# A change to a kernel

A Trainium2 kernel in raw Bass. Each change is traced through the code before it is run; then its result is given, and at the end why.

## The inputs

From the reference program:

~~~python
kernel_name = 'mk_gps_d2_gnn_r8_571f91'
~~~

The reference program's inputs, by name, type and shape:

~~~text
x: float32 [6250, 256]
src: int32 [206250]
dst: int32 [206250]
L0_gnn_Wq: float32 [256, 256]
L0_gnn_bq: float32 [256]
L0_gnn_Wk: float32 [256, 256]
L0_gnn_bk: float32 [256]
L0_gnn_Wv: float32 [256, 256]
L0_gnn_bv: float32 [256]
L0_gnn_Wo: float32 [256, 256]
L0_gnn_bo: float32 [256]
L0_mix_W_qkv: float32 [256, 768]
L0_mix_b_qkv: float32 [768]
L0_mix_W_out: float32 [256, 256]
L0_mix_b_out: float32 [256]
L0_ffn_W1: float32 [256, 1024]
L0_ffn_b1: float32 [1024]
L0_ffn_Wg: float32 [1024, 8]
L0_ffn_bg: float32 [8]
L0_ffn_Wd: float32 [8, 1024, 256]
L0_ffn_bd: float32 [8, 256]
L1_gnn_W_left: float32 [512, 256]
L1_gnn_b_left: float32 [256]
L1_gnn_W_right: float32 [256, 256]
L1_mix_Wq: float32 [256, 256]
L1_mix_bq: float32 [256]
L1_mix_Wk: float32 [256, 256]
L1_mix_bk: float32 [256]
L1_mix_Wv: float32 [256, 256]
L1_mix_bv: float32 [256]
L1_mix_Wfc: float32 [256, 256]
L1_mix_bfc: float32 [256]
L1_ffn_W_gat: float32 [256, 16]
L1_ffn_att_src: float32 [4, 4]
L1_ffn_att_dst: float32 [4, 4]
L1_ffn_b_gat: float32 [16]
L1_ffn_ln_gamma: float32 [16]
L1_ffn_ln_beta: float32 [16]
L1_ffn_W1: float32 [4, 256, 512]
L1_ffn_b1: float32 [4, 512]
L1_ffn_W2: float32 [4, 512, 256]
L1_ffn_b2: float32 [4, 256]
L1_ffn_edge_index: int32 [2, 131072]
~~~

## The kernel

This version passes the check below. Parts that the changes do not touch are left out, as marked.

~~~python
from contextlib import ExitStack
import numpy as np
import concourse.bass as bass
from concourse import mybir
ALU = mybir.AluOpType
ACT = mybir.ActivationFunctionType
F32 = mybir.dt.float32
BF16 = mybir.dt.bfloat16
I32 = mybir.dt.int32
AX = mybir.AxisListType
P = 128
N = 6250
C = 256
NT = 50
# ... lines 15 to 25 left out
def after_dma(eng, sem, t, per=1):
    wait_reg(eng, sem, (t + 1 + PRIME) * (16 * per))
def loaded(eng, sem, t, s, per=1, slots=2):
    wait_reg(eng, sem, (t - s) * (16 * per // slots) + 16 * per)
class Chain:
    def __init__(self, eng, sem, per):
        self.eng, self.sem, self.per = eng, sem, per
# ... lines 33 to 66 left out
def semaphores(nc, c, before="", after=""):
    held = []
    def sem(name):
        held.append(nc.alloc_semaphore(before + name + after))
        return held[-1]
# ... lines 72 to 80 left out
def row_of(ap):
    return ap.rearrange("(a n) -> a n", a=1)
def prime(sp, sems, dma_sems=()):
# ... lines 84 to 93 left out
        sem = semaphores(nc, c)
# ... lines 95 to 141 left out
BLK = 13
LA = 1612
NBA = LA // BLK
HEADS = 8
DK = C // HEADS
NSUP = 806
STEP = 2 * P
NSTEP = 856
SC = 7
NSP = SC * P
CS = 8
CT = 2 * CS
NCH = NSTEP // CS
TW = 3 * P + 1
D33 = DK + 1
VW = HEADS * D33
KW = C + VW
class LaneLists:
# ... lines 160 to 164 left out
        sb = lambda name, shape, dt=F32: c.enter_context(nc.sbuf_tensor("l_" + name, shape, dt))
# ... lines 166 to 173 left out
        self.same_done, self.kept = sem("l_same_done"), sem("l_kept")
# ... lines 175 to 182 left out
    def keep(self, sp):
        sp.wait_ge(self.in_done, 64)
        sp.wait_ge(self.same_done, 1)
        sp.dma_start(self.k.SRCL, self.k.srci[:]).then_inc(self.kept, 16)
        sp.dma_start(self.k.SAMEL, self.k.same[:]).then_inc(self.kept, 16)
        sp.wait_ge(self.kept, 32)
# ... lines 189 to 191 left out
    def dve_start(self, dve):
        k, dstf = self.k, self.dstf
        link = self.link = Chain(dve, self.dve_done, None)
# ... lines 195 to 202 left out
        dve.tensor_tensor(k.same[:, 1:LA], dstf[:, 1:LA], dstf[:, 0:LA - 1], ALU.is_equal).then_inc(self.same_done, 1)
# ... lines 204 to 225 left out
def project_nodes(nc, k, w):
    W3 = 6 * C
    with ExitStack() as c:
        sb = lambda name, shape, dt=F32: c.enter_context(nc.sbuf_tensor(name, shape, dt))
        sem = semaphores(nc, c)
# ... lines 231 to 268 left out
        q2_done, acc_done = sem("q2_done"), sem("acc_done")
# ... lines 270 to 273 left out
        tiles = [var_ready, rstd_ready, xn_done, xT_ps, xT_sb, proj_done, evac_done, mean_done, sq_done,
# ... lines 275 to 301 left out
        def _(sp):
# ... lines 303 to 307 left out
            for tile, src, o, n in [(braw, w["L0_gnn_bq"], 0, C), (braw, w["L0_gnn_bk"], C, C), (braw, w["L0_gnn_bv"], 2 * C, C),
                                    (bcat, w["L0_mix_b_qkv"], 3 * C, 3 * C)]:
                sp.dma_start(tile[:, o:o + n], src.partition_broadcast(P)).then_inc(w_in, 16)
# ... lines 311 to 339 left out
        def _(dve):
# ... lines 341 to 388 left out
            dve.tensor_copy(bcat[:, 0:3 * C].rearrange("p (g h d) -> p g h d", g=3, h=HEADS), by_head(braw[:])).then_inc(w_turned, 1)
# ... lines 390 to 398 left out
            dve.tensor_scalar(cn[:], cr[:], 1e-12, float(np.sqrt(N)), ALU.max, ALU.mult).then_inc(fin, 1)
# ... lines 400 to 406 left out
        def _(act):
            step = Chain(act, act_step, 2)
            def head(t, s):
                after(act, xT_ps, t)
                after(act, proj_done, t - 1)
                act.activation(xT[:], psT[:], ACT.Copy).then_inc(xT_sb, 1)
# ... lines 413 to 426 left out
        def _(pe):
# ... lines 428 to 442 left out
            def tail(t, s, fill):
# ... lines 444 to 451 left out
                last.then_inc(acc_done, 1)
# ... lines 453 to 464 left out
def rank_nodes(nc, k, cnt, nt, length, start, pos_i, inc_i, tag):
    with ExitStack() as c:
        sb = lambda name, shape, dt=F32: c.enter_context(nc.sbuf_tensor(name + tag, shape, dt))
        sem = semaphores(nc, c, after=tag)
# ... lines 469 to 473 left out
        psA = c.enter_context(nc.psum_tensor("psA" + tag, [P, 512], F32))
        psB = c.enter_context(nc.psum_tensor("psB" + tag, [P, 512], F32))
        summed, step = sem("summed"), sem("rank_step")
# ... lines 477 to 505 left out
def at(eng, sem, c, per, i):
    v = c * per + i + 1
    if not isinstance(v, int) or v > 0:
        wait_reg(eng, sem, v)
def plan_steps(nc, k, w):
    with ExitStack() as c:
        sb = lambda name, shape, dt=F32: c.enter_context(nc.sbuf_tensor("p_" + name, shape, dt))
        sem = semaphores(nc, c, before="p_")
# ... lines 514 to 521 left out
        a_i, bsc_i = sb("a_i", [P, SC], I32), sb("bsc_i", [P, SC], I32)
        bsr, first = sb("bsr", [1, NSP]), sb("first", [1, NSP])
        ls, ld = sb("ls", [P, SC, STEP], I32), sb("ld", [P, SC, STEP], I32)
        lsf, ldf, rel = (sb(x, [P, SC, STEP]) for x in ("lsf", "ldf", "rel"))
# ... lines 526 to 528 left out
        flg = sb("flg", [P, SC, 2, 4])
        turned = sb("turned", [P, NSP, 2])
        turned_i = sb("turned_i", [P, NSP, 2], I32)
        psA = c.enter_context(nc.psum_tensor("p_psA", [P, 512], F32))
# ... lines 533 to 540 stand in the diff
        TT = 2 * NSP
        def on_steps(ap):
            return ap.rearrange("(c p) -> p c", p=P)
        def on_tiles(ap):
            return ap.rearrange("(c p g) -> p c g", p=P, g=2)
        @block.sync
        def _(sp):
# ... lines 548 to 550 left out
            sp.dma_start(row_of(k.SRCP[EA:NSUP * STEP]), pad[:, 0, :]).then_inc(copied, 16)
            sp.dma_start(row_of(k.DSTP[EA:NSUP * STEP]), pad[:, 1, :]).then_inc(copied, 16)
            sp.dma_start(row_of(k.DLAST[0:1]), none[:]).then_inc(ends_out, 16)
            sp.dma_start(row_of(k.DFIRST[TT:TT + 1]), none[:]).then_inc(ends_out, 16)
            sp.wait_ge(b_done, 2)
            sp.dma_start(on_steps(k.STEPB), bsc[:], allow_slow_non_contiguous=True).then_inc(steps_out, 16)
            sp.dma_start(on_steps(k.STEPI), bsc_i[:], allow_slow_non_contiguous=True).then_inc(steps_out, 16)
            sp.wait_ge(steps_out, 32)
            sp.dma_start(bsr[:], row_of(k.STEPB)).then_inc(steps_in, 16)
            sp.dma_start(k.step_i[:], row_of(k.STEPI)).then_inc(steps_in, 16)
            sp.wait_ge(ends_done, 2)
            sp.dma_start(on_tiles(k.DFIRST[0:TT]), df[:], allow_slow_non_contiguous=True).then_inc(ends_out, 16)
            sp.dma_start(on_tiles(k.DLAST[1:TT + 1]), dz[:], allow_slow_non_contiguous=True).then_inc(ends_out, 16)
# ... lines 564 to 571 stand in the diff
            sp.wait_ge(flags_done, 1)
            sp.dma_start(k.FLG.rearrange("(c p g) f -> p c (g f)", p=P, g=2), flg[:].rearrange("p c g f -> p c (g f)")).then_inc(kept, 16)
# ... lines 574 to 580 stand in the diff
            pool.memset(pad[:, 1, :], N).then_inc(padded, 1)
            pool.memset(none[:], -7.0).then_inc(padded, 1)
            pool.iota(sidx_i[:], [[P, SC]], 0, 1).then_inc(padded, 1)
            pool.memset(T3[:, :, 0:1], -BIG).then_inc(padded, 1)
# ... lines 585 to 587 left out
            for lst, tab in ((ld, k.DSTP), (ls, k.SRCP)):
                for j in range(SC):
                    pool.indirect_dma_start(lst[:, j, :], None, tab.rearrange("(a b) -> a b", b=STEP),
                                            bass.IndirectOffsetOnAxis(ap=a_i[:, j:j + 1], axis=0)).then_inc(gathered, 16)
        @block.tensor
        def _(pe):
            pe.matmul(psA[:, 0:NT], k.ones[:], k.cnt[:], start=True, stop=True).then_inc(summed, 1)
            for r in range(2):
                pe.wait_ge(lists_done, 1 + 2 * r)
                if r:
                    pe.wait_ge(turn_sb, 1)
                for i in range(2 * SC):
                    table = rel if r == 0 else lsf
# ... lines 601 to 603 left out
        def _(dve):
# ... lines 605 to 624 left out
            link(dve.tensor_tensor(cmp[:], sidx[:].unsqueeze(2).to_broadcast([P, SC, NT]),
                                   TI[:].unsqueeze(1).to_broadcast([P, SC, NT]), ALU.is_ge))
            link(dve.tensor_reduce(bs[:], cmp[:], AX.X, ALU.add))
            link(dve.tensor_tensor(cmp[:], cmp[:], dl[:].unsqueeze(1).to_broadcast([P, SC, NT]), ALU.mult))
            link(dve.tensor_reduce(xs[:], cmp[:], AX.X, ALU.add))
            link(dve.tensor_tensor(a[:], sidx[:], xs[:], ALU.subtract))
            dve.tensor_scalar(a_i[:], a[:], float(NSUP - 1), None, ALU.min).then_inc(a_done, 1)
            dve.tensor_scalar(bsc[:], bs[:], float(NT - 1), None, ALU.min).then_inc(b_done, 1)
            dve.wait_ge(b_done, 1)
# ... lines 634 to 641 stand in the diff
            dve.tensor_copy(df[:].rearrange("p c g -> p (c g)"), d[:, :, 0]).then_inc(ends_done, 1)
            dve.tensor_copy(dz[:].rearrange("p c g -> p (c g)"), d[:, :, P - 1]).then_inc(ends_done, 1)
            for j in range(SC):
                last = dve.tensor_scalar(rel[:, j, :], ldf[:, j, :], b128[:, j:j + 1], None, ALU.subtract)
            last.then_inc(lists_done, 1)
            dve.wait_ge(lists_done, 1)
# ... lines 648 to 651 left out
            dve.tensor_scalar(T3[:, :, P + 1:TW], T3[:, :, P + 1:TW], -BIG, None, ALU.mult).then_inc(lists_done, 1)
            dve.tensor_copy(lsf[:], ls[:]).then_inc(lists_done, 1)
# ... lines 654 to 664 left out
            dve.tensor_scalar(flg[:, :, :, 3], both[:], -1.0, None, ALU.add).then_inc(flags_done, 1)
# ... lines 666 to 674 left out
def window_masks(nc, k):
    with ExitStack() as c:
        sb = lambda name, shape, dt=F32: c.enter_context(nc.sbuf_tensor("wm_" + name, shape, dt))
        sem = semaphores(nc, c, before="wm_")
# ... lines 679 to 681 left out
        made, step = sem("made"), sem("step")
        block = c.enter_context(nc.Block())
        @block.gpsimd
        def _(pool):
            pool.iota(col_i[:], [[1, P]], 0, 0).then_inc(made, 1)
            pool.iota(part_i[:], [[1, 1]], 0, 1).then_inc(made, 1)
        @block.vector
        def _(dve):
            link = Chain(dve, step, None)
            link.start_once()
            dve.wait_ge(made, 2)
            link(dve.tensor_scalar(low_i[:], part_i[:], HEADS - 1, None, ALU.bitwise_and))
            link(dve.tensor_scalar(part_i[:], part_i[:], 3, None, ALU.logical_shift_right))
            link(dve.tensor_scalar(col_i[:], col_i[:], HEADS - 1, None, ALU.bitwise_and))
            link(dve.tensor_copy(low[:], low_i[:]))
            link(dve.tensor_copy(high[:], part_i[:]))
            link(dve.tensor_copy(colh[:], col_i[:]))
            link(dve.tensor_scalar(k.selh[:], k.iota[:, 0:HEADS], low[:, 0:1], None, ALU.is_equal))
            link(dve.tensor_scalar(k.maskj[:], k.iota[:, 0:CT], high[:, 0:1], None, ALU.is_equal))
            link(dve.tensor_scalar(k.selT[:], colh[0:HEADS, :], k.part[0:HEADS, 0:1], None, ALU.is_equal))
# ... lines 702 to 708 stand in the diff
        kv = sb("kv", [P, 2, CT, KW])
        oht = sb("oht", [P, 2, CT * P])
        oh = k.hold[:, 0:2 * CT * P].rearrange("p (s t n) -> p s t n", s=2, t=CT)
        t3 = k.hold[:, 2 * CT * P:2 * CT * P + 2 * TW].rearrange("p (s f) -> p s f", s=2)
# ... lines 713 to 719 stand in the diff
        R, E = (sb(n, [P, P]) for n in ("R", "E"))
        rhs1 = sb("rhs1", [P, 2, CT])
        xs, ys, rhs2 = sb("xs", [HEADS, CT + 1]), sb("ys", [HEADS, CT + 1]), sb("rhs2", [HEADS, 2, CT])
        junk, inr = sb("junk", [P, 2, CT]), sb("inr", [P, 2])
        fd, fx, gm, ohrow = sb("fd", [HEADS, 1]), sb("fx", [HEADS, 1]), sb("gm", [HEADS, HEADS]), sb("ohrow", [HEADS, P])
        psQ = c.enter_context(nc.psum_tensor("e_psQ", [P, 2, 4, C], F32))
        psA = c.enter_context(nc.psum_tensor("e_psA", [P, 2, 512], F32))
        psX = c.enter_context(nc.psum_tensor("e_psX", [P, 512], F32))
# ... lines 728 to 742 stand in the diff
        def chunks(eng, body):
            body(0, 0)
            body(1, 1)
            with eng.Fori(1, (NCH - 3) // 2) as j:
# ... lines 747 to 749 left out
                body(i, i % 2)
        def first_of(i):
            return isinstance(i, int) and i == 0
        def last_of(i):
# ... lines 754 to 763 stand in the diff
            def ahead(i, s):
                at(sp, q_ps, i - 2, 4, 3)
                sp.dma_start(oht[:, s, :], k.REL.rearrange("s e -> (s e)")[bass.ds(i * CT * P, CT * P)].partition_broadcast(P))\
# ... lines 767 to 781 stand in the diff
            def body(i, s):
                if inside(i + 2):
                    ahead(i + 2, s)
                if inside(i + 1):
                    behind(i + 1, 1 - s)
# ... lines 787 to 792 stand in the diff
                loaded(pool, idx_in[s], i, s)
                for g in range(4):
                    at(pool, agg_ps, i - 2, CS, 2 * g + 1)
                    for t in range(4 * g, 4 * g + 4):
                        pool.indirect_dma_start(kv[:, s, t, :], None, k.KV,
                                                bass.IndirectOffsetOnAxis(ap=idx[:, s, t:t + 1], axis=0)).then_inc(kv_in[s][g], 16)
# ... lines 799 to 833 stand in the diff
                                     acc[:, bass.ds(b[t // 2 % 4] + 1, 1), 0:C].rearrange("p a n -> p (a n)"), start=True, stop=True)
                last.then_inc(q_ps, 1)
            def turn_scores(i):
# ... lines 837 to 853 stand in the diff
                expand(0, 0, g, b)
            turn_scores(0)
            b = windows(mybir.EngineType.PE, CS, 4)
            expand(1, 1, 0, b)
            expand(1, 1, 1, b)
            def body(i, s):
                more = inside(i + 1)
# ... lines 861 to 877 stand in the diff
                at(pe, pv_done, i - 1, 4, 3)
                pe.transpose(psP[:, 0:P], E[:], k.ident[:]).then_inc(p_ps, 1)
                if inside(i + 2):
                    b = windows(mybir.EngineType.PE, i * CS + 2 * CS, 4)
                    expand(i + 2, s, 0, b)
# ... lines 883 to 896 stand in the diff
            dve.memset(xs[:], -BIG).then_inc(set_done, 1)
            dve.memset(ys[:], -BIG).then_inc(set_done, 1)
            dve.wait_ge(set_done, 2)
            link = Chain(dve, x_step, LINKS)
            def score(i, s, g):
                tiles = slice(4 * g, 4 * g + 4)
                loaded(dve, kv_in[s][g], i, s, per=4)
                at(dve, q_ps, i, 4, g)
                dve.tensor_tensor(kv[:, s, tiles, 0:C], psQ[:, g % 2], kv[:, s, tiles, 0:C], ALU.mult).then_inc(mul_done, 1)
                at(dve, mul_done, i, 4, g)
                dve.tensor_reduce(S[:, tiles, :], kv[:, s, tiles, 0:C].rearrange("p t (h d) -> p t h d", h=HEADS), AX.X, ALU.add)\
                    .then_inc(s_done, 1)
            def scans(i, s):
# ... lines 910 to 913 left out
                dve.tensor_tensor(rhs1[:], k.maskj[:].unsqueeze(1).to_broadcast([P, 2, CT]),
                                  FL[:, P - 1:P + 1].unsqueeze(2).to_broadcast([P, 2, CT]), ALU.mult).then_inc(x1_done, 1)
            def carries(i, s):
# ... lines 917 to 921 left out
                dve.tensor_tensor(rhs2[:, 1, :], ys[:, 1:CT + 1], flg[:, s, 1:CT + 1, 0], ALU.add).then_inc(x2_done, 1)
# ... lines 923 to 939 left out
            def weigh(i, s, g):
                tiles = slice(4 * g, 4 * g + 4)
                v = kv[:, s, tiles, C:KW].rearrange("p t (h d) -> p t h d", h=HEADS)
                if g == 0:
                    at(dve, p_ps, i, 1, 0)
                p = psP[:, 4 * g * HEADS:(4 * g + 4) * HEADS].rearrange("p (t h) -> p t h", h=HEADS)\
                    .unsqueeze(3).to_broadcast([P, 4, HEADS, D33])
                dve.tensor_tensor(v, p, v, ALU.mult).then_inc(pv_done, 1)
            def correct(i, b):
                at(dve, fac_ps, i, 1, 0)
# ... lines 950 to 991 stand in the diff
                weigh(i, s, 0)
                correct(i, b)
# ... lines 994 to 1007 stand in the diff
    with ExitStack() as c:
        sb = lambda name, shape, dt=F32: c.enter_context(nc.sbuf_tensor(name + tag, shape, dt))
        sem = semaphores(nc, c, after=tag)
# ... lines 1011 to 1017 left out
        ends_in, step, exp_done, spread, turned, joined, stored, pool_set = (sem("j_" + n) for n in (
# ... lines 1019 to 1023 left out
        def _(sp):
            sp.dma_start(ends[:], table.rearrange("(p i) f -> p i f", i=length)[:, length - 1, :]).then_inc(ends_in, 16)
# ... lines 1026 to 1037 left out
        def _(dve):
            link = Chain(dve, step, None)
            link.start_once()
            dve.tensor_scalar(diag[:], k.ident[:], last_node, None, ALU.mult).then_inc(diag_done, 1)
# ... lines 1042 to 1046 left out
            for h in range(heads):
                if H:
                    m = D1 * H + h
                    dve.tensor_scalar(diag[:], k.ident[:], ends[:, m:m + 1], None, ALU.mult).then_inc(diag_done, 1)
# ... lines 1051 to 1055 left out
                    dve.wait_ge(exp_done, h + 1)
# ... lines 1057 to 1067 left out
        def _(act):
            if H:
                for h in range(H):
                    act.wait_ge(x_done, h + 1)
                    act.activation(X[:], X[:], ACT.Exp, scale=scale).then_inc(exp_done, 1)
        @block.tensor
        def _(pe):
            pe.wait_ge(diag_done, 1)
            pe.matmul(ps[:, 0:P], k.ones[:], diag[:], start=True, stop=True).then_inc(spread, 1)
            for h in range(heads):
                if H:
                    pe.wait_ge(diag_done, h + 2)
                    pe.matmul(ps[:, 0:P], k.ones[:], diag[:], start=True, stop=True).then_inc(spread, 1)
                pe.wait_ge(wm_done, h + 1)
                pe.transpose(psW[:, 0:P], X[:], k.ident[:]).then_inc(turned, 1)
# ... lines 1083 to 1088 left out
TG = EG // P
HG = 64
LG = EG // P + HG
HE = 4
SB = 8
class GatCount:
# ... lines 1095 to 1098 left out
        sb = lambda name, shape, dt=F32: c.enter_context(nc.sbuf_tensor("c_" + name, shape, dt))
# ... lines 1100 to 1127 left out
    def dve_start(self, dve):
        k, nat, nat_i, tmp_i = self.k, self.nat, self.nat_i, self.tmp_i
        link = self.link = Chain(dve, self.setup, None)
        link.start_once()
        dve.wait_ge(self.nat_in, 32)
        dve.tensor_scalar(nat[:, 0, :], nat_i[:, 0, :], float(N - 1), None, ALU.min).then_inc(self.nat_done, 1)
# ... lines 1134 to 1153 left out
def attention_output(nc, k, w):
    with ExitStack() as c:
        sb = lambda name, shape, dt=F32: c.enter_context(nc.sbuf_tensor("b_" + name, shape, dt))
        sem = semaphores(nc, c, before="b_")
        wo, wout = sb("wo", [P, KC, C]), sb("wout", [P, KC, C])
        bias, bias2 = sb("bias", [P, C]), sb("bias2", [P, C])
# ... lines 1160 to 1169 left out
        step, z_done, att_done, ps_T, sb_T, ps_O, xb_done, out_done = (sem(n) for n in (
            "step", "z_done", "att_done", "ps_T", "sb_T", "ps_O", "xb_done", "out_done"))
        count = GatCount(nc, k, w, c, sem)
# ... lines 1173 to 1175 left out
        def _(sp):
# ... lines 1177 to 1180 left out
            sp.dma_start(bias[:], w["L0_mix_b_out"].partition_broadcast(P)).then_inc(w_in, 16)
            sp.dma_start(bias2[:], w["L0_gnn_bo"].partition_broadcast(P)).then_inc(w_in, 16)
# ... lines 1183 to 1194 left out
        def _(dve):
            link = Chain(dve, step, None)
            link.start_once()
            def attend(t, s):
# ... lines 1199 to 1201 left out
                dve.tensor_tensor(att[:, s, :].rearrange("p (d h) -> p h d", h=HEADS), v, r, ALU.mult).then_inc(att_done, 1)
            def finish(t, s, first=False):
# ... lines 1204 to 1207 left out
                dve.tensor_tensor(xo[:, s, :], xt[:, s, :], bias[:], ALU.add).then_inc(xb_done, 1)
# ... lines 1209 to 1233 left out
        def _(act):
            def body(t, s):
                after(act, ps_T, t)
                after(act, ps_O, t - 2)
                act.activation(aT[:, s], psT[:, 0:6], ACT.Copy).then_inc(sb_T, 1)
# ... lines 1239 to 1267 left out
        sb = lambda name, shape, dt=F32: c.enter_context(nc.sbuf_tensor("o_" + name, shape, dt))
# ... lines 1269 to 1271 left out
        self.oht = sb("oht", [P, 2, SB, P])
# ... lines 1273 to 1316 left out
        link = Chain(dve, self.setup, None)
# ... lines 1318 to 1411 left out
GT = 5
# ... lines 1413 to 1417 left out
def routed_ffn(nc, k, w, second, x_in_dram, x_out_dram):
    EX = 4 if second else 8
# ... lines 1420 to 1422 left out
    with ExitStack() as c:
        sb = lambda name, shape, dt=F32: c.enter_context(nc.sbuf_tensor(name + tag, shape, dt))
        sem = semaphores(nc, c, after=tag)
# ... lines 1426 to 1436 left out
        if not second:
            wg, bg = sb("wg", [P, MH, EX]), sb("bg", [P, EX])
            L, X8, oh, cand = (sb(n, [P, GT, EX]) for n in ("L", "X8", "oh", "cand"))
# ... lines 1440 to 1534 left out
        def _(dve):
# ... lines 1536 to 1580 left out
            def body(g, s, more):
# ... lines 1582 to 1586 left out
                for i in range(GT):
                    acc = xg[:, s, i, :]
# ... lines 1589 to 1616 left out
        def _(act):
            act.wait_ge(w_in, 16 * (16 if second else 20))
            def body(g, s, more):
# ... lines 1620 to 1625 left out
                for m in range(MH):
                    if sort and m in breaks:
                        sort.act_step(act, *slot(g, breaks.index(m)))
                    for h in range(2):
                        after_step(act, hp_done, g, HS, 2 * m + h)
                        act.activation(H[:, m, h * HALF:(h + 1) * HALF], psH[:, h, 0:HALF], ACT.Gelu,
                                       bias=b1[:, m:m + 1]).then_inc(h_done, 1)
# ... lines 1633 to 1694 left out
def normed_nodes(nc, k, w):
    CA = C + 1
    with ExitStack() as c:
        sb = lambda name, shape, dt=F32: c.enter_context(nc.sbuf_tensor("n_" + name, shape, dt))
        sem = semaphores(nc, c, before="n_")
# ... lines 1700 to 1706 left out
        set_done, var_ready, rstd_ready, xn_done, xm_done, acc_done, stored, ln_step, fin = (sem(n) for n in (
# ... lines 1708 to 1778 left out
def fold_second_layer(nc, k, w):
    CA = C + 1
    with ExitStack() as c:
        sb = lambda name, shape, dt=F32: c.enter_context(nc.sbuf_tensor("g_" + name, shape, dt))
        sem = semaphores(nc, c, before="g_")
# ... lines 1784 to 1799 left out
        w_in, iota_done, step, turned, turned_sb, mm, mm_sb = (sem(n) for n in (
# ... lines 1801 to 1893 left out
SLE = 4
def edge_sums(nc, k):
    with ExitStack() as c:
        sb = lambda name, shape, dt=F32: c.enter_context(nc.sbuf_tensor("s_" + name, shape, dt))
        sem = semaphores(nc, c, before="s_")
        idx = sb("idx", [P, SLE, BLK], I32)
# ... lines 1900 to 1902 left out
        idx_in = [sem(f"idx_in{s}") for s in range(SLE)]
        x_in = [sem(f"x_in{s}") for s in range(SLE)]
        stored = [sem(f"stored{s}") for s in range(SLE)]
        step, sums_done, set_done, carried = sem("step"), sem("sums_done"), sem("set_done"), sem("carried")
# ... lines 1907 to 1964 left out
def second_layer_nodes(nc, k, w):
    with ExitStack() as c:
        sb = lambda name, shape, dt=F32: c.enter_context(nc.sbuf_tensor("m_" + name, shape, dt))
        sem = semaphores(nc, c, before="m_")
        idx = sb("idx", [P, 2, 2], I32)
# ... lines 1970 to 1987 left out
        stored_x, stored_g, ln_step, step = sem("stored_x"), sem("stored_g"), sem("ln_step"), sem("step")
# ... lines 1989 to 2007 left out
        def _(pool):
            def gather(t, s):
                after(pool, idx_done, t)
                after(pool, hn_done, t - 2)
                for i, tab in enumerate((k.PS, k.INS)):
                    pool.indirect_dma_start(r[:, s, i, :], None, tab,
                                            bass.IndirectOffsetOnAxis(ap=idx[:, s, i:i + 1], axis=0)).then_inc(r_in[s], 16)
# ... lines 2015 to 2019 left out
        def _(dve):
# ... lines 2021 to 2026 left out
            def index(t, s):
# ... lines 2028 to 2030 left out
                dve.tensor_copy(idx[:, s, 1:2], k.inc_i[:, bass.ds(t, 1)]).then_inc(idx_done, 1)
            def body(t, s):
# ... lines 2033 to 2037 left out
                dve.tensor_scalar(hn[:], rsum[:], rc[:, bass.ds(t, 1)], None, ALU.mult).then_inc(hn_done, 1)
# ... lines 2039 to 2066 left out
        def _(act):
            def body(t, s):
                after(act, ps_T, t)
                after(act, ps_O, t - 1)
                act.activation(hT[:], psT[:], ACT.Copy).then_inc(sb_T, 1)
                after(act, ps_U, t)
                after(act, ps_G, t - 1)
                act.activation(yT[:], psU[:], ACT.Copy).then_inc(sb_U, 1)
# ... lines 2075 to 2103 left out
def gat_edges(nc, k):
    GB = 16
    R = 24
    with ExitStack() as c:
        sb = lambda name, shape, dt=F32: c.enter_context(nc.sbuf_tensor("t_" + name, shape, dt))
        sem = semaphores(nc, c, before="t_")
# ... lines 2110 to 2113 left out
        same, bias = sb("same", [P, LG]), sb("bias", [P, LG])
        gn = sb("gn", [P, NT, R])
        gr = sb("gr", [P, 2, GB, R])
        idx = sb("idx", [P, 2, GB], I32)
        first_f, first_i, g0 = sb("first_f", [P, 1]), sb("first_i", [P, 1], I32), sb("g0", [P, R])
        sd_in, gn_in, zeroed, zero_st, placed, z_in, first_done, g0_in, moved, idx_done, step, e_done, x_done, p_done, stored = (
            sem(n) for n in ("sd_in", "gn_in", "zeroed", "zero_st", "placed", "z_in", "first_done", "g0_in", "moved",
# ... lines 2121 to 2126 left out
        def _(sp):
# ... lines 2128 to 2130 left out
            sp.wait_ge(zeroed, 1)
# ... lines 2132 to 2139 left out
        def _(pool):
            pool.memset(z[:], 0.0).then_inc(zeroed, 1)
# ... lines 2142 to 2146 left out
            pool.wait_ge(first_done, 1)
            pool.indirect_dma_start(g0[:], None, k.G, bass.IndirectOffsetOnAxis(ap=first_i[:], axis=0)).then_inc(g0_in, 16)
            def gather(b, s):
                after(pool, idx_done, b)
                after(pool, moved, b - 2)
                for j in range(GB):
                    pool.indirect_dma_start(gr[:, s, j, :], None, k.G,
                                            bass.IndirectOffsetOnAxis(ap=idx[:, s, j:j + 1], axis=0)).then_inc(g_in[s], 16)
            ring(pool, gather, n=nb)
        @block.vector
        def _(dve):
# ... lines 2158 to 2167 left out
            dve.tensor_copy(first_i[:], first_f[:]).then_inc(first_done, 1)
            def index(b, s):
                dve.tensor_copy(idx[:, s, :], sd[:, bass.ds(b * GB, GB), 0]).then_inc(idx_done, 1)
            def move(b, s):
                loaded(dve, g_in[s], b, s, per=GB)
                dve.tensor_copy(g[:, bass.ds(b * GB, GB), :], gr[:, s]).then_inc(moved, 1)
# ... lines 2174 to 2215 left out
def gat_gates(nc, k, w):
    R = 24
    with ExitStack() as c:
        sb = lambda name, shape, dt=F32: c.enter_context(nc.sbuf_tensor("h_" + name, shape, dt))
        sem = semaphores(nc, c, before="h_")
# ... lines 2221 to 2231 left out
        v_in, r_in, step, d_done, d_exp, var_done, rstd_done, x_done, x_exp = (sem(n) for n in (
# ... lines 2233 to 2235 left out
        def _(sp):
            for i, n in enumerate(("L1_ffn_b_gat", "L1_ffn_ln_gamma", "L1_ffn_ln_beta")):
                sp.dma_start(vec[:, i, :], w[n].partition_broadcast(P)).then_inc(v_in, 16)
# ... lines 2239 to 2310 left out
def program(nc, w, out, scratch):
    k = Core()
    with ExitStack() as c:
        sb = lambda name, shape, dt=F32: c.enter_context(nc.sbuf_tensor(name, shape, dt))
        k.ident, k.ones = sb("ident", [P, P]), sb("ones", [P, P])
# ... lines 2316 to 2327 left out
        k.STEPB, k.STEPI, k.FIRST = scratch("STEPB", [NSP]), scratch("STEPI", [NSP], I32), scratch("FIRST", [NSP])
        k.DLAST, k.DFIRST = scratch("DLAST", [2 * NSP + 1]), scratch("DFIRST", [2 * NSP + 1])
        k.SRCL, k.SAMEL = scratch("SRCL", [P, LA], I32), scratch("SAMEL", [P, LA])
        k.first, k.last = sb("first", [P, 1]), sb("last", [P, 1])
# ... lines 2332 to 2343 left out
        k.SD, k.ZD = scratch("SD", [P * LG, 2], I32), scratch("ZD", [P * LG, HE])
        k.PG, k.ING = scratch("PG", [P * LG, 24]), scratch("ING", [P + 1, 24])
        constants(nc, k, w["x"])
        with ExitStack() as ca:
            lane = lambda name, dt: ca.enter_context(nc.sbuf_tensor(name, [P, LA], dt))
            k.srci, k.dsti, k.same = lane("srci", I32), lane("dsti", I32), lane("same", F32)
            project_nodes(nc, k, w)
            rank_nodes(nc, k, k.cnt[:], NT, LA, k.start[:], k.pos_i[:], k.inc_i[:], "_a")
        with ExitStack() as cg:
            k.hold = cg.enter_context(nc.sbuf_tensor("hold", [P, 5 * TG], F32))
# ... lines 2354 to 2362 stand in the diff
                    window_masks(nc, k)
                    edge_attention(nc, k, w)
                attention_output(nc, k, w)
            rank_nodes(nc, k, k.cnt2[:], HG, LG, k.start2[:], k.pos2_i[:], k.inc2_i[:], "_g")
            routed_ffn(nc, k, w, False, k.X1, k.X2)
        with ExitStack() as ca:
            lane = lambda name, dt: ca.enter_context(nc.sbuf_tensor(name, [P, LA], dt))
            k.srci, k.same = lane("srci2", I32), lane("same2", F32)
# ... lines 2371 to 2397 left out
~~~

## The check

Each version is built for the chip and then run in the instruction-level simulator with its race detector on. The run must end, and the outputs must be finite and agree with the reference within bounds. A version can fail by a data race, a semaphore race, a deadlock, NaN or inf, wrong values, a read of memory that it has not written, or a refusal by the build. The simulator fills memory that was never written with NaN and refuses most reads of bytes that still belong to an earlier tile. The race detector takes semaphore waits and drains, with what follows from them, as order. Queue order serves between TensorE's matmuls and transposes, except in the row-tile case below; on another engine it does not order a compute instruction's write after an earlier compute instruction's read, whatever the distance. It also counts as data races, when nothing orders them, two engines on one PSUM bank and 32-partition quadrant, reads included; two matmuls from different row tiles of one tiling mode into one bank and quadrant; and two Pool instructions in which different Q7 cores both read or both write the same 16 partitions, the cores being counted from each operand's start partition. A wait on an engine's compute instruction covers its earlier compute instructions. Most reads of SBUF or PSUM bytes last written under another tensor's name are refused, padding included.

## Change 1, to the kernel above

~~~diff
--- before.py
+++ after.py
@@ -533,8 +533,8 @@
         psS = c.enter_context(nc.psum_tensor("p_psS", [P, 4, 4, P], F32))
         padded, copied, summed, step, a_done, b_done = (sem(x) for x in (
             "padded", "copied", "summed", "step", "a_done", "b_done"))
-        gathered, steps_out, steps_in, first_done, lists_done, ends_done = (sem(x) for x in (
-            "gathered", "steps_out", "steps_in", "first_done", "lists_done", "ends_done"))
+        gathered, steps_out, steps_in, lists_done, ends_done = (sem(x) for x in (
+            "gathered", "steps_out", "steps_in", "lists_done", "ends_done"))
         ends_out, ends_in, flags_done, turn_ps, turn_sb, kept = (sem(x) for x in (
             "ends_out", "ends_in", "flags_done", "turn_ps", "turn_sb", "kept"))
         block = c.enter_context(nc.Block())
@@ -564,8 +564,6 @@
             sp.wait_ge(ends_out, 64)
             sp.dma_start(pl[:], on_tiles(k.DLAST[0:TT]), allow_slow_non_contiguous=True).then_inc(ends_in, 16)
             sp.dma_start(nf[:], on_tiles(k.DFIRST[1:TT + 1]), allow_slow_non_contiguous=True).then_inc(ends_in, 16)
-            sp.wait_ge(first_done, 2)
-            sp.dma_start(row_of(k.FIRST), first[:]).then_inc(kept, 16)
             sp.wait_ge(lists_done, 2)
             sp.dma_start(k.REL.rearrange("(c p) e -> p c e", p=P), rel[:]).then_inc(kept, 16)
             sp.dma_start(k.T3D.rearrange("(c p g) f -> p c (g f)", p=P, g=2), T3[:].rearrange("p (c g) f -> p c (g f)", g=2)).then_inc(kept, 16)
@@ -574,7 +572,7 @@
             sp.wait_ge(turn_sb, 2)
             sp.dma_start(k.SRCI, turned_i[:].rearrange("p s g -> p (s g)")).then_inc(kept, 16)
             sp.dma_start(k.RELT, turned[:].rearrange("p s g -> p (s g)")).then_inc(kept, 16)
-            sp.wait_ge(kept, 16 * 6)
+            sp.wait_ge(kept, 16 * 5)
         @block.gpsimd
         def _(pool):
             pool.memset(pad[:, 0, :], 0).then_inc(padded, 1)
@@ -634,8 +632,10 @@
             dve.tensor_copy(bsc_i[:], bsc[:]).then_inc(b_done, 1)
             link(dve.tensor_scalar(b128[:], bs[:], float(P), None, ALU.mult))
             dve.wait_ge(steps_in, 32)
-            dve.memset(first[:, 0:1], 0.0).then_inc(first_done, 1)
-            dve.tensor_tensor(first[:, 1:NSP], bsr[:, 1:NSP], bsr[:, 0:NSP - 1], ALU.is_equal).then_inc(first_done, 1)
+            dve.memset(first[:, 0:1], 0.0)
+            link(dve.tensor_tensor(first[:, 1:NSP], bsr[:, 1:NSP], bsr[:, 0:NSP - 1], ALU.is_equal))
+            link(dve.scalar_tensor_tensor(out=first[:], in0=bsr[:], scalar=float(-NT - 1), in1=first[:], op0=ALU.add, op1=ALU.mult))
+            link(dve.tensor_scalar(k.step_r[:], first[:], float(NT + 1), None, ALU.add))
             dve.wait_ge(gathered, 16 * 2 * SC)
             link(dve.tensor_copy(ldf[:], ld[:]))
             d = ldf[:].rearrange("p c (g e) -> p (c g) e", e=P)
@@ -702,7 +702,7 @@
             link(dve.tensor_scalar(k.negpart[:], k.part[:], -1.0, None, ALU.mult))
 def edge_attention(nc, k, w):
     scale = float(DK) ** -0.5
-    LINKS = 11
+    LINKS = 10
     with ExitStack() as c:
         sb = lambda name, shape, dt=F32: c.enter_context(nc.sbuf_tensor("e_" + name, shape, dt))
         sem = semaphores(nc, c, before="e_")
@@ -713,7 +713,6 @@
         flg = sb("flg", [HEADS, 2, CT + 1, 4])
         idx = sb("idx", [P, 2, CT], I32)
         relt = sb("relt", [P, 2, CT])
-        first = sb("first", [P, 2, CS])
         S = sb("S", [P, CT, HEADS])
         FL = sb("FL", [P, 2 * P])
         F, L = FL[:, 0:P], FL[:, P:2 * P]
@@ -728,15 +727,15 @@
         psP = c.enter_context(nc.psum_tensor("e_psP", [P, 512], F32))
         ST, M1, M2, FAC = psX[:, 0:P], psX[0:HEADS, P:P + 2 * CT], psX[:, 2 * P:2 * P + 2 * CT], psX[:, 3 * P:3 * P + HEADS]
         set_done, table_in, q_in, zeroed = sem("set_done"), sem("table_in"), sem("q_in"), sem("zeroed")
-        rel_in, t3_in, flg_in, idx_in, relt_in, first_in = ([sem(f"{n}_in{s}") for s in range(2)] for n in (
-            "rel", "t3", "flg", "idx", "relt", "first"))
+        rel_in, t3_in, flg_in, idx_in, relt_in = ([sem(f"{n}_in{s}") for s in range(2)] for n in (
+            "rel", "t3", "flg", "idx", "relt"))
         kv_in = [[sem(f"kv_in{s}_{g}") for g in range(4)] for s in range(2)]
         q_ps, st_ps, m1_ps, m2_ps, p_ps, fac_ps, agg_ps = (sem(n) for n in (
             "q_ps", "st_ps", "m1_ps", "m2_ps", "p_ps", "fac_ps", "agg_ps"))
         mul_done, s_done, x1_done, x2_done, x3_done, g_done, pv_done, acc_done = (sem(n) for n in (
             "mul_done", "s_done", "x1_done", "x2_done", "x3_done", "g_done", "pv_done", "acc_done"))
-        exp_done, oht_done, oh_done, oht_abs, oh_abs = (sem(n) for n in (
-            "exp_done", "oht_done", "oh_done", "oht_abs", "oh_abs"))
+        exp_done, oht_done, oh_done, oht_abs, oh_abs, fac_done = (sem(n) for n in (
+            "exp_done", "oht_done", "oh_done", "oht_abs", "oh_abs", "fac_done"))
         x_step = sem("x_step")
         block = c.enter_context(nc.Block())
         acc = k.QA
@@ -754,10 +753,10 @@
             return isinstance(i, int) and i == NCH - 1
         def inside(i):
             return not isinstance(i, int) or i < NCH
-        def windows(engine, first, n):
+        def windows(engine, first, n, table=k.step_i):
             return nc.values_load_multi_w_load_instructions(
-                k.step_i[0:1, bass.ds(first, n)], engines=[engine], min_val=0, max_val=NT - 1,
-                skip_runtime_bounds_check_because="the table holds the window of each step, made as min(count, NT - 1)")[1]
+                table[0:1, bass.ds(first, n)], engines=[engine], min_val=0, max_val=NT + 1 if table is k.step_r else NT - 1,
+                skip_runtime_bounds_check_because="the tables hold the window of each step, min(count, NT - 1), or NT + 1")[1]
         @block.sync
         def _(sp):
             sp.dma_start(acc[:, 1:NT + 1, 0:C], k.Q.rearrange("(t p) c -> p t c", p=P)).then_inc(q_in, 16)
@@ -767,15 +766,13 @@
                     .then_inc(rel_in[s], 16)
                 at(sp, s_done, i - 2, 4, 3)
                 sp.dma_start(idx[:, s, :], k.SRCI[:, bass.ds(i * CT, CT)]).then_inc(idx_in[s], 16)
-                at(sp, oh_done, i - 2, 1, 0)
+                at(sp, oh_done, i - 2, 2, 1)
                 sp.dma_start(relt[:, s, :], k.RELT[:, bass.ds(i * CT, CT)]).then_inc(relt_in[s], 16)
             def behind(i, s):
                 at(sp, x3_done, i - 2, 1, 0)
                 sp.dma_start(t3[:, s, :], k.T3D[bass.ds(i * CT, CT), :].unsqueeze(1).to_broadcast([CT, HEADS, TW])).then_inc(t3_in[s], 16)
                 sp.dma_start(flg[:, s].rearrange("p t f -> p (t f)"),
                              k.FLG.rearrange("t f -> (t f)")[bass.ds(i * CT * 4, (CT + 1) * 4)].partition_broadcast(HEADS)).then_inc(flg_in[s], 16)
-                at(sp, acc_done, i - 2, CS, CS - 1)
-                sp.dma_start(first[:, s, :], k.FIRST[bass.ds(i * CS, CS)].partition_broadcast(P)).then_inc(first_in[s], 16)
             ahead(0, 0)
             ahead(1, 1)
             behind(0, 0)
@@ -787,6 +784,7 @@
             chunks(sp, body)
         @block.gpsimd
         def _(pool):
+            pool.memset(acc[:, NT + 1, :], 0.0).then_inc(zeroed, 1)
             pool.memset(acc[:, 0, :], 0.0).then_inc(zeroed, 1)
             pool.memset(acc[:, 1:NT + 1, C:VW], 0.0).then_inc(zeroed, 1)
             def gather(i, s):
@@ -799,35 +797,86 @@
             chunks(pool, gather)
         @block.scalar
         def _(act):
-            def mask_nodes(i, s):
-                loaded(act, rel_in[s], i, s)
-                act.activation(oht[:, s, :], oht[:, s, :], ACT.Abs, bias=k.negpart[:, 0:1]).then_inc(oht_abs, 1)
-                at(act, oht_abs, i, 1, 0)
-                act.activation(oht[:, s, :], oht[:, s, :], ACT.Relu, bias=k.ones[:, 0:1], scale=-1.0).then_inc(oht_done, 1)
-            def mask_edges(i, s):
-                loaded(act, relt_in[s], i, s)
-                at(act, agg_ps, i - 2, CS, CS - 1)
-                for t in range(CT):
+            HT = CT * P // 2
+            def far_nodes(i, s, h):
+                if h == 0:
+                    loaded(act, rel_in[s], i, s)
+                o = oht[:, s, h * HT:(h + 1) * HT]
+                act.activation(o, o, ACT.Abs, bias=k.negpart[:, 0:1]).then_inc(oht_abs, 1)
+            def mask_nodes(i, s, h):
+                at(act, oht_abs, i, 2, h)
+                o = oht[:, s, h * HT:(h + 1) * HT]
+                act.activation(o, o, ACT.Relu, bias=k.ones[:, 0:1], scale=-1.0).then_inc(oht_done, 1)
+            def far_edges(i, s, tiles):
+                if tiles[0] == 0:
+                    loaded(act, relt_in[s], i, s)
+                    at(act, agg_ps, i - 2, CS, CS - 1)
+                for t in tiles:
                     last = act.activation(oh[:, s, t, :], k.iota[:], ACT.Abs, bias=relt[:, s, t:t + 1])
-                last.then_inc(oh_abs, 1)
-                at(act, oh_abs, i, 1, 0)
-                act.activation(oh[:, s], oh[:, s], ACT.Relu, bias=k.ones[:, 0:1], scale=-1.0).then_inc(oh_done, 1)
-            mask_nodes(0, 0)
-            mask_edges(0, 0)
-            mask_nodes(1, 1)
+                if tiles[-1] % (CT // 2) == CT // 2 - 1:
+                    last.then_inc(oh_abs, 1)
+            def mask_edges(i, s, h):
+                at(act, oh_abs, i, 2, h)
+                o = oh[:, s, h * CS:(h + 1) * CS]
+                act.activation(o, o, ACT.Relu, bias=k.ones[:, 0:1], scale=-1.0).then_inc(oh_done, 1)
+            def keep(i, u, b):
+                at(act, agg_ps, i, CS, u)
+                act.activation(acc[:, bass.ds(b[u], 1), :].rearrange("p a n -> p (a n)"), psA[:, u % 2, 0:VW], ACT.Copy)\
+                    .then_inc(acc_done, 1)
+            for i in range(2):
+                for h in range(2):
+                    far_nodes(i, i, h)
+                for h in range(2):
+                    mask_nodes(i, i, h)
+                if i == 0:
+                    far_edges(0, 0, range(0, CT // 2))
+                    far_edges(0, 0, range(CT // 2, CT))
+                    for h in range(2):
+                        mask_edges(0, 0, h)
             def body(i, s):
-                if inside(i + 2):
-                    mask_nodes(i + 2, s)
+                more, most, old = inside(i + 1), inside(i + 2), not first_of(i)
+                if old:
+                    b = windows(mybir.EngineType.Activation, i * CS - CS, CS + 4)
+                    before, b = b[0:CS], b[CS:]
+                else:
+                    b = windows(mybir.EngineType.Activation, 0, 4)
+                for h in range(2):
+                    if old:
+                        keep(i - 1, 2 + h, before)
+                    if most:
+                        far_nodes(i + 2, s, h)
+                for h in range(2):
+                    if old:
+                        keep(i - 1, 4 + h, before)
+                    if most:
+                        mask_nodes(i + 2, s, h)
+                if more:
+                    far_edges(i + 1, 1 - s, range(0, 3))
+                for h in range(2):
+                    if old:
+                        keep(i - 1, 6 + h, before)
+                    if more:
+                        far_edges(i + 1, 1 - s, range(3 + 2 * h, 5 + 2 * h))
                 at(act, x3_done, i, 1, 0)
                 act.activation(E[:], R[:], ACT.Exp, scale=scale)
                 act.activation(fx[:], fd[:], ACT.Exp, scale=scale).then_inc(exp_done, 1)
-                if inside(i + 1):
-                    mask_edges(i + 1, 1 - s)
+                if more:
+                    far_edges(i + 1, 1 - s, range(7, 8))
+                    far_edges(i + 1, 1 - s, range(8, CT))
+                for h in range(2):
+                    keep(i, h, b)
+                    if more:
+                        mask_edges(i + 1, 1 - s, h)
+                if last_of(i):
+                    b = windows(mybir.EngineType.Activation, i * CS, CS)
+                    for u in range(2, CS):
+                        keep(i, u, b)
+                    at(act, acc_done, i, CS, CS - 1)
             chunks(act, body)
         @block.tensor
         def _(pe):
             def expand(i, s, g, b):
-                at(pe, oht_done, i, 1, 0)
+                at(pe, oht_done, i, 2, g // 2)
                 at(pe, mul_done, i, 4, g - 2)
                 for t in range(4 * g, 4 * g + 4):
                     last = pe.matmul(psQ[:, g % 2, t % 4, :], oht[:, s, t * P:(t + 1) * P],
@@ -837,17 +886,21 @@
                 at(pe, s_done, i, 4, 3)
                 at(pe, x3_done, i - 1, 1, 0)
                 pe.transpose(ST, S[:].rearrange("p t h -> p (t h)"), k.ident[:]).then_inc(st_ps, 1)
-            def sums(i, s, g):
+            def sums(i, s, g, r):
                 at(pe, pv_done, i, 4, g)
-                if g == 0:
-                    at(pe, oh_done, i, 1, 0)
+                if g % 2 == 0:
+                    at(pe, oh_done, i, 2, g // 2)
                 for u in (2 * g, 2 * g + 1):
                     at(pe, acc_done, i, CS, u - 2)
                     pe.matmul(psA[:, u % 2, 0:VW], oh[:, s, 2 * u, :], kv[:, s, 2 * u, C:KW], start=True, stop=False)
-                    pe.matmul(psA[:, u % 2, 0:VW], oh[:, s, 2 * u + 1, :], kv[:, s, 2 * u + 1, C:KW], start=False, stop=True)\
-                        .then_inc(agg_ps, 1)
+                    pe.matmul(psA[:, u % 2, 0:VW], oh[:, s, 2 * u + 1, :], kv[:, s, 2 * u + 1, C:KW], start=False, stop=False)
+                    at(pe, acc_done, i, CS, u - 1)
+                    if u == 0:
+                        at(pe, fac_done, i, 1, 0)
+                    pe.matmul(psA[:, u % 2, 0:VW], k.ident[:], acc[:, bass.ds(r[u % 4], 1), :].rearrange("p a n -> p (a n)"),
+                              start=False, stop=True).then_inc(agg_ps, 1)
             pe.wait_ge(q_in, 16)
-            pe.wait_ge(zeroed, 2)
+            pe.wait_ge(zeroed, 3)
             for g in range(4):
                 if g % 2 == 0:
                     b = windows(mybir.EngineType.PE, 2 * g, 4)
@@ -861,17 +914,18 @@
                 if more:
                     b = windows(mybir.EngineType.PE, i * CS + CS + 4, 4)
                 if not first_of(i):
-                    sums(i - 1, 1 - s, 1)
+                    sums(i - 1, 1 - s, 1, windows(mybir.EngineType.PE, i * CS - CS, 4, k.step_r))
                 at(pe, x1_done, i, 1, 0)
                 pe.matmul(M1, k.selh[:], rhs1[:].rearrange("p a t -> p (a t)"), start=True, stop=True).then_inc(m1_ps, 1)
                 if not first_of(i):
-                    sums(i - 1, 1 - s, 2)
+                    r = windows(mybir.EngineType.PE, i * CS - CS + 4, 4, k.step_r)
+                    sums(i - 1, 1 - s, 2, r)
                 if more:
                     expand(i + 1, 1 - s, 2, b)
                 at(pe, x2_done, i, 1, 0)
                 pe.matmul(M2, k.selT[:], rhs2[:].rearrange("p a t -> p (a t)"), start=True, stop=True).then_inc(m2_ps, 1)
                 if not first_of(i):
-                    sums(i - 1, 1 - s, 3)
+                    sums(i - 1, 1 - s, 3, r)
                 if more:
                     expand(i + 1, 1 - s, 3, b)
                 at(pe, exp_done, i, 1, 0)
@@ -883,14 +937,14 @@
                 at(pe, g_done, i, 1, 0)
                 pe.matmul(FAC, k.ones[0:1, :], k.ones[0:1, 0:HEADS], start=True, stop=False)
                 pe.matmul(FAC, ohrow[:], gm[:], start=False, stop=True).then_inc(fac_ps, 1)
-                sums(i, s, 0)
+                sums(i, s, 0, windows(mybir.EngineType.PE, i * CS, 4, k.step_r))
                 if more:
                     turn_scores(i + 1)
                 if inside(i + 2):
                     expand(i + 2, s, 1, b)
                 if last_of(i):
                     for g in range(1, 4):
-                        sums(i, s, g)
+                        sums(i, s, g, windows(mybir.EngineType.PE, i * CS + g // 2 * 4, 4, k.step_r))
             chunks(pe, body)
         @block.vector
         def _(dve):
@@ -950,42 +1004,24 @@
                 if not isinstance(i, int) or i:
                     at(dve, acc_done, i - 1, CS, CS - 1)
                 row = acc[:, bass.ds(b[0], 1), :].rearrange("p a (h d) -> p (a h) d", h=HEADS)
-                link(dve.tensor_tensor(row, row, FAC.unsqueeze(2).to_broadcast([P, HEADS, D33]), ALU.mult))
-            def add(i, s, g, b):
-                if g == 0:
-                    loaded(dve, first_in[s], i, s)
-                for u in (2 * g, 2 * g + 1):
-                    row = acc[:, bass.ds(b[u], 1), :].rearrange("p a n -> p (a n)")
-                    at(dve, agg_ps, i, CS, u)
-                    at(dve, acc_done, i, CS, u - 1)
-                    dve.scalar_tensor_tensor(out=row, in0=row, scalar=first[:, s, u:u + 1], in1=psA[:, u % 2, 0:VW],
-                                             op0=ALU.mult, op1=ALU.add).then_inc(acc_done, 1)
+                dve.tensor_tensor(row, row, FAC.unsqueeze(2).to_broadcast([P, HEADS, D33]), ALU.mult).then_inc(fac_done, 1)
             for g in range(4):
                 score(0, 0, g)
             def body(i, s):
                 link.start(i)
                 more, old = inside(i + 1), not first_of(i)
-                if old:
-                    b = windows(mybir.EngineType.DVE, i * CS - CS, 2 * CS)
-                    before, b = b[0:CS], b[CS:]
-                else:
-                    b = windows(mybir.EngineType.DVE, 0, CS)
+                b = windows(mybir.EngineType.DVE, i * CS, 1)
                 if old:
                     weigh(i - 1, 1 - s, 2)
                 scans(i, s)
-                if old:
-                    add(i - 1, 1 - s, 1, before)
                 if more:
                     score(i + 1, 1 - s, 0)
                 carries(i, s)
                 if old:
                     weigh(i - 1, 1 - s, 3)
-                    add(i - 1, 1 - s, 2, before)
                 if more:
                     score(i + 1, 1 - s, 1)
                 maxima(i, s)
-                if old:
-                    add(i - 1, 1 - s, 3, before)
                 if more:
                     score(i + 1, 1 - s, 2)
                 rescale(i)
@@ -994,14 +1030,10 @@
                 weigh(i, s, 1)
                 if more:
                     score(i + 1, 1 - s, 3)
-                add(i, s, 0, b)
                 link.end()
                 if last_of(i):
-                    for g in range(1, 4):
-                        if g > 1:
-                            weigh(i, s, g)
-                        add(i, s, g, b)
-                    at(dve, acc_done, i, CS, CS - 1)
+                    weigh(i, s, 2)
+                    weigh(i, s, 3)
             chunks(dve, body)
 def join_lanes(nc, k, table, length, last_node, first_node, H, D1, scale, incoming, tag):
     W = (D1 + 1) * H if H else D1
@@ -2354,9 +2386,9 @@
             k.lo, k.hi, k.dcol = (k.hold[:, i * TG:(i + 1) * TG] for i in range(3))
             k.pair = k.hold[:, 3 * TG:5 * TG].bitcast(I32).rearrange("p (t i) -> p t i", i=2)
             with ExitStack() as ce:
-                k.QA = ce.enter_context(nc.sbuf_tensor("QA", [P, NT + 1, VW], F32))
+                k.QA = ce.enter_context(nc.sbuf_tensor("QA", [P, NT + 2, VW], F32))
                 with ExitStack() as cw:
-                    k.step_i = cw.enter_context(nc.sbuf_tensor("step_i", [1, NSP], I32))
+                    k.step_i, k.step_r = (cw.enter_context(nc.sbuf_tensor(n, [1, NSP], I32)) for n in ("step_i", "step_r"))
                     k.selh, k.maskj, k.selT, k.negpart = (cw.enter_context(nc.sbuf_tensor(n, s, F32)) for n, s in (
                         ("selh", [P, HEADS]), ("maskj", [P, CT]), ("selT", [HEADS, P]), ("negpart", [P, 1])))
                     plan_steps(nc, k, w)
~~~

### Trace

1. Hunks in order.
 - plan_steps semaphores: `first_done` dropped.
 - SP: the `k.FIRST` store and its wait dropped; `kept` target goes from 96 to 80.
 - DVE: `first` becomes a chained computation ending in `k.step_r` (int32, [1, NSP]).
 - edge_attention: `LINKS` 11 to 10; tile `first` and `first_in` gone; `fac_done` added; `windows` takes a table.
 - SP: `oh_done` wait now per 2; the FIRST load is gone.
 - Pool: memset of `acc` row NT+1 (51), a third `zeroed`.
 - ACT: masks split in halves; new `keep` copies psA into `acc` and increments `acc_done`.
 - PE: `sums` adds a third matmul, identity times an `acc` row, with waits on `acc_done` and `fac_done`; `zeroed` target 3.
 - DVE: `add` removed; `correct` increments `fac_done`.
 - program: QA has NT+2 rows; `step_r` allocated.

2. Is the plan_steps arithmetic right? `first` is 0 or 1; then `(bsr - 51) * first`, then `+ 51`. Same window gives bs (0..49); a new window or element 0 gives 51. The memset of element 0 carries no increment, but the link on the following `tensor_tensor` is waited on, and a wait on an engine's compute instruction covers its earlier compute instructions. `bsr` is guarded by `dve.wait_ge(steps_in, 32)`. The Chain body is left out; its use here matches other dependent sequences.

3. `kept`: the remaining DMAs are REL, T3D, FLG, SRCI, RELT, five times 16 = 80. This agrees with `16 * 5`. The two visible uses of `first_done` both leave.

4. Row 51: QA has rows 0..51, and `max_val` NT+1 = 51 fits. `pool.memset(acc[:, NT + 1, :], 0.0)` writes all 264 columns. Rows 1..50 get columns 0:C from q_in and C:VW from a memset; row 0 is a memset. PE does `pe.wait_ge(zeroed, 3)` and `q_in` before reading. So the identity matmul meets no unwritten bytes.

5. Sizes: QA grows by 264 * 4 = 1056 bytes and `step_r` takes 3584 bytes; the total cannot be formed because EG is unseen. PSUM is unchanged. The third matmul has K = 128 and 264 columns, inside one 2 KiB bank, fp32 from SBUF to PSUM: legal. ACT reading PSUM and writing fp32 SBUF is legal too.

6. Accumulation flags: for each u the first matmul has `start=True`, then two with `start=False`. Bank u%2 is reused only after `at(pe, acc_done, i, CS, u - 2)`, that is, after ACT has read it. No two groups are open in one bank. ACT reads bank u%2 while PE may write the other bank, so no bank is shared.

7. Half indices. HT = 1024 columns = 8 tiles; `expand` with g uses tiles 4g..4g+3, half g//2: right. `sums` with g uses tiles 4g..4g+3 and waits `oh_done` at even g: right. `oh_abs` increments when the last tile modulo 8 is 7: the ranges (0,3), (3,5), (5,7), (7,8), (8,16) give two increments per chunk. SP's `at(sp, oh_done, i - 2, 2, 1)` is the second of two.

8. Window registers: PE for g = 1 loads at (i-1)*8 and uses r[2], r[3]; g = 2 and 3 load at +4 and use r[0..3]. ACT loads 12 from (i-1)*8, split 8 and 4; `keep(i, h, b)` uses b[0], b[1]. The last chunk reloads 8. All match.

9. LINKS: `correct` loses its one link, 11 - 1 = 10; the removed `add` used none. Is `row` still ordered? `correct` waits `acc_done` (i-1, 7); PE waits `fac_done` at u == 0, so its read follows. `keep` follows `agg_ps`. The Q row being overwritten belongs to window b-1, whose expansions preceded on PE.

10. Now the wait cycle. `acc_done` comes only from ACT's `keep`. With `at`'s value c * per + i + 1, chunk 0: body(0) on ACT runs far_nodes and mask_nodes for chunk 2, then far_edges(1, 1, range(0, 3)), whose `at(act, agg_ps, i - 2, CS, CS - 1)` gives -8 + 7 + 1 = 0 and is skipped. After the exponentials, `keep(0, 0, b)` and `keep(0, 1, b)` bring `acc_done` to 2. PE's `sums(0, 0, 0, ...)` feeds them: u = 0 needs fac_done 1; u = 1 needs acc_done 1. `body(0)` finishes.

11. body(1, 1) on ACT. Order: keep(0,2), far_nodes(3, h=0), keep(0,3), far_nodes(3, h=1), keep(0,4), mask_nodes, keep(0,5), mask_nodes. `acc_done` can reach 6. PE meanwhile: sums(0, 0, 1) releases agg_ps 3 and 4; sums(0, 0, 2) releases 5 and 6 once x1_done and pv_done arrive. The rel_in load for chunk 3 waits only for q_ps (1, 3), already produced during body(0). So this much progresses.

12. Next on ACT: `far_edges(i + 1, 1 - s, range(0, 3))` with i = 1, that is far_edges(2, 0, range(0, 3)). `tiles[0] == 0`, so it executes `at(act, agg_ps, i - 2, CS, CS - 1)` with i = 2: value 0 * 8 + 7 + 1 = 8. The keeps for u = 6 and 7 stand after this call, in the third `for h in range(2)` loop (`keep(i - 1, 6 + h, before)`).

13. Who raises `agg_ps` to 8? PE's sums(0, 0, 3), u = 7. Its first two matmuls need acc_done (0, 5) = 6, available. Then `at(pe, acc_done, i, CS, u - 1)` with u = 7 needs 0 * 8 + 6 + 1 = 7, which is keep(0, 6). Only the third matmul carries `.then_inc(agg_ps, 1)`. So `agg_ps` stays at 7 while ACT waits for 8, and `acc_done` stays at 6 while PE waits for 7.

14. Can anything else break this? ACT's queue is strict FIFO, as the Trainium skill's PSUM page says of ScalarE, so keep(0, 6) cannot pass the blocked wait. No other instruction increments `acc_done` (DVE's `add` is gone) or `agg_ps`. In the earlier version the same ACT wait was harmless, since DVE evacuated psA independently of ACT; moving evacuation onto ACT behind that wait closes the loop. Any middle chunk i repeats it: the wait is for agg_ps 8i, with keep(i-1, 6) behind it.

15. Remaining: after the stall DVE's `correct(1, b)` waits for acc_done 8, and Pool's gather for chunk 2, g = 3, waits for agg_ps (0, 7) = 8. Both join the hang. Nothing seen earlier, in plan_steps or chunk 0, shows an unordered access.

16. Weighing: the cycle between ACT (agg_ps 8) and PE (acc_done 7) in body(1, 1) is certain on every schedule and is the first fault met. The forecast is a deadlock in the second chunk.

Verdict before the run: it deadlocks (chance of passing: 3 in 100).

### Result

The version deadlocked.

~~~text
DeadlockException: Deadlock detected!
simulate(): machine quiescent with 10 timeline(s) still parked — deadlock:
  Core 0: PE waits for ACT, ACT waits for PE.
  The program has branches, so an instruction said to be still to come may never run.
  Core 0: PE is stuck at I-23035 (FusedRegOps, just before kernel.py:900): e_acc_done (Sem136) is 6 and must be >= 7. ACT I-2516 (Activation, kernel.py:824) would add 1, but comes 4 instructions after I-2506, where ACT is stuck; 49 more instructions would add to it.
  Core 0: ACT is stuck at I-2506 (Activation, kernel.py:815): e_agg_ps (Sem128) is 7 and must be >= 8. PE I-3753 (Matmult, kernel.py:900) would add 1, but comes 1 instruction after I-23035, where PE is stuck; 48 more instructions would add to it.
  Core 0: PL is stuck at I-2103 (EventSemaphore, just before kernel.py:795): e_agg_ps (Sem128) is 7 and must be >= 8. PE I-3753 (Matmult, kernel.py:900) would add 1, but comes 1 instruction after I-23035, where PE is stuck; 48 more instructions would add to it.
  Core 0: SP is stuck at I-1843 (EventSemaphore, just before kernel.py:765): e_q_ps (Sem122) is 11 and must be >= 12. PE I-3775 (Matmult, kern
~~~

## Trying a fix

Steps 12 and 13 found it: ACT wants `e_agg_ps` 8 and has 7, PE wants `e_acc_done` 7 and has 6. The repair must put `keep(i - 1, 6, before)` ahead of the `agg_ps` wait in `far_edges`, which must itself stay to protect `oh`.

~~~diff
--- before.py
+++ after.py
@@ -851,11 +851,9 @@
                     if most:
                         mask_nodes(i + 2, s, h)
-                if more:
-                    far_edges(i + 1, 1 - s, range(0, 3))
                 for h in range(2):
                     if old:
                         keep(i - 1, 6 + h, before)
                     if more:
-                        far_edges(i + 1, 1 - s, range(3 + 2 * h, 5 + 2 * h))
+                        far_edges(i + 1, 1 - s, range(3 * h, 3 + 4 * h))
                 at(act, x3_done, i, 1, 0)
                 act.activation(E[:], R[:], ACT.Exp, scale=scale)
~~~

`keep(i - 1, 6, before)` needs `agg_ps` 7 only and raises `acc_done` to 7, so PE can finish u = 7 and release ACT's wait for 8. Ranges (0, 3) and (3, 7) still cover tiles 0 to 6, and `oh_abs` still rises twice a chunk. The other waits close no visible cycle. The remaining risk is a race in left-out lines that the early stall hid. Chance of passing: 87 in 100.

The patched version passed the check.

The pass confirms the order of `keep` and `far_edges`; on a chip the patched version was not run. It cures the fault, and both the full wait and the change stay. "The repair must put" is too strong: tiles 0 to 7 of `oh` are read by u = 0 to 3, so a wait for 4 would serve there, with 8 before tile 8. That overlap is given up: all the tiles now follow `keep(i - 1, 6, before)`.

## Why change 1 failed

A wait must not stand, on an in-order engine, ahead of the instruction that its own release depends on. That rests on the code's waits and on the PSUM page of the Trainium skill: ScalarE's queue is strict FIFO. In the passing kernel ACT's same wait was safe because DVE's `add` emptied `psA`. A chip would hang too (not run).

The trace in hindsight. The forecast was right, and steps 12 and 13 decided it. Step 3 is false in "two visible uses of `first_done`": there are three, one wait and two increments. Step 15 is false that "DVE's `correct(1, b)` waits for acc_done 8" at the stall: the wait has that value, but `rescale(i)` stands before it and needs `exp_done`, whose activation ACT has not reached, so DVE is held earlier. Its Pool claim, 8, is confirmed. Step 2 rested on the left-out Chain body and step 5 formed no total; the patched version's pass settles both for the simulator.

To carry over. When draining PSUM moves onto an in-order engine that also waits on the matmul semaphore, check for each such wait that every drain the awaited matmul needs stands before it; otherwise move the wait behind those drains, or narrow it to the tiles actually overwritten.
